# A change to a kernel

A Trainium2 kernel in raw Bass. Each change is traced through the code before it is run; then its result is given, and at the end why.

## The kernel

This version passes the check below. Parts that the changes do not touch are left out, as marked.

~~~python
from contextlib import ExitStack
import concourse.bass as bass
from concourse import mybir
F32 = mybir.dt.float32
F32R = mybir.dt.float32r
BF16 = mybir.dt.bfloat16
I32 = mybir.dt.int32
ALU = mybir.AluOpType
ACT = mybir.ActivationFunctionType
AX = mybir.AxisListType
ds = bass.ds
P = 128
LN_EPS = 1e-5
BIG = 1.0e30
def apart(eng, passed):
    eng.sem_inc(passed, 1)
class Tickets:
    def __init__(self, eng, sem, base=0):
        self.eng, self.sem, self.base, self.n = eng, sem, base, 0
    def done(self, ins):
        ins.then_inc(self.sem, 1)
        self.n += 1
        return self.n
    def need(self, ticket):
        self.eng.wait_ge(self.sem, self.base + ticket)
    def link(self, ins):
        self.need(self.done(ins))
def bass_two_layers(nc, x, W1, b1, W2, b2, W3, b3, Wr, Wg, Wu, Wd, WkT, WqT, WvT, WuT, kln_w, kln_b, qln_w, qln_b,
                    cent, ebias, Ws_up, Ws_down, W_up, W_down, out):
    B, L, D = x.shape
    T = B * L
    NT = T // P
    N = W2.shape[1]
    M1 = D + 2 * N
    E1, _, I1 = Wg.shape
    JC = -(-I1 // P)
    IP = JC * P
    K1 = 2
    SUB = 4
    NPIECE = NT // SUB
    REG = T + P
# ... lines 42 to 48 left out
    with ExitStack() as ctx:
        def sb(name, shape, dt):
            return ctx.enter_context(nc.sbuf_tensor(name, shape, dt))
        def sem(name):
            return ctx.enter_context(nc.semaphore(name))
        ps = ctx.enter_context(nc.psum_tensor("ps", [P, 8, 512], F32))
        bank = [ps[:, i, :] for i in range(8)]
        x_res = sb("x_res", [P, NT, D], F32)
        ident = sb("ident", [P, P], F32)
        eps_c = sb("eps_c", [P, 1], F32)
        RT = 2 * SUB
        NR = NT // RT
# ... lines 61 to 70 left out
        def sb1(name, shape, dt):
            return first.enter_context(nc.sbuf_tensor(name, shape, dt))
# ... lines 73 to 75 left out
        mva = sb1("mva", [P, RT, 2], F32)
        lnva = sb1("lnva", [P, RT], F32)
        rstda = sb1("rstda", [P, RT], F32)
        stb = sb1("stb", [P, RT, 6], F32)
        mvb = sb1("mvb", [P, RT, 2], F32)
# ... lines 81 to 87 stand in the diff
        trif = sb1("trif", [P, P], F32)
        zrow = sb1("zrow", [P, P], F32)
        wr_s = sb1("wr_s", [P, E1], F32)
        rev9 = sb1("rev9", [P, RT, E1], F32)
        off9 = sb1("off9", [P, E1], F32)
# ... lines 93 to 99 stand in the diff
        bcs = sb1("bcs", [P, RT], F32)
        lg = sb1("lg", [P, RT, E1], F32)
        r9 = sb1("r9", [P, 4, RT, E1], F32)
        r1 = sb1("r1", [P, 8, RT], F32)
        sel = sb1("sel", [P, RT, E1], BF16)
        pick = sb1("pick", [P, NT, K1, E1], F32)
        posf = sb1("posf", [P, NT, K1], F32)
        posi = sb1("posi", [P, 2, RT, K1], I32)
        base = sb1("base", [P, E1], F32)
        stg = sb1("stg", [P, E1 * I1], F32)
        stu = sb1("stu", [P, E1 * I1], F32)
        std = sb1("std", [P, E1 * JC * D], F32)
        wgh = sb1("wgh", [P, E1 * I1], F32R)
        wgl = sb1("wgl", [P, E1 * I1], F32R)
        wuh = sb1("wuh", [P, E1 * I1], F32R)
        wul = sb1("wul", [P, E1 * I1], F32R)
        wd2 = sb1("wd2", [P, E1 * JC, 2, D], F32R)
# ... lines 117 to 129 left out
        sp = mix.enter_context(nc.sbuf_tensor("sp", [P, 2, 3, SUB, D], F32))
# ... lines 131 to 147 left out
        def high(name, shape, dt):
            return ctx.enter_context(nc.sbuf_tensor(name, shape, dt, side="right"))
# ... lines 150 to 158 left out
        def sb2(name, shape, dt):
            return attn.enter_context(nc.sbuf_tensor(name, shape, dt))
        H = 16
        S = D // H
# ... lines 163 to 182 left out
        identb = sb2("identb", [P, P], BF16)
# ... lines 184 to 228 left out
        small_in = sem("small_in")
        wg_in, wu_in, wd_in = sem("wg_in"), sem("wu_in"), sem("wd_in")
        w_hi, w_lo = sem("w_hi"), sem("w_lo")
        consts = sem("consts")
        pool_own, dve_own, act_own = sem("pool_own"), sem("dve_own"), sem("act_own")
        dve_passed, pool_passed = sem("dve_passed"), sem("pool_passed")
        mv1, rs1, xn1, tr1, tc1, zz1, zc1, sp1 = (sem(n) for n in (
            "ln1_stats", "ln1_rstd", "ln1_out", "ln1_T", "ln1_T_copied", "mix_z", "mix_z_copied", "mix_softplus"))
        mv2, rs2, xn2, tr2, tc2, lg2, df2, ex2, sl2, rk2, ps2 = (sem(n) for n in (
            "ln2_stats", "ln2_rstd", "ln2_out", "ln2_T", "ln2_T_copied", "r1_logits", "r1_diff", "r1_exp",
            "r1_sel", "r1_rank", "r1_pos"))
        scat = [sem("scat0"), sem("scat1")]
# ... lines 241 to 258 left out
            "ln4_stats", "ln4_rstd", "ln4_out", "ln4_T", "ln4_T_copied", "x4_parts", "r2_logits", "r2_copied", "r2_exp",
            "r2_weights", "r2_T", "r2_done"))
        u_up, u_cw, u_sg, u_h, u_hh, u_hl, u_dn, u_oT, u_y, u_T = (sem(n) for n in (
# ... lines 262 to 268 stand in the diff
                             "qk_spread", "v_spread"))
        c_T, c_qT, c_kT, c_S1, c_mx, c_nm, c_T2, c_q2, c_S2, c_P, c_PV, c_OT, c_F1, c_F2, c_F3, c_F4, c_F5, c_F6 = (
            sem(n) for n in ("qk_T", "q_T_copied", "k_T_copied", "scores_q", "row_max", "max_spread", "q2_T", "q2_T_copied",
                             "scores_k", "probs", "pv", "pv_copied", "att_T", "att_norm", "att_T2", "att_T2_copied",
                             "att_proj", "x3"))
        R1 = I1 - (JC - 1) * P
        QU = E1 * I1 // (NPIECE // 2 - 1)
        QC = E1 * JC // (NPIECE // 2 - 1)
        stv = std[:, :].rearrange("p (e j d) -> p e j d", e=E1, j=JC)
        stc = std[:, :].rearrange("p (c d) -> p c d", d=D)
        wdf = wd2[:, :, :, :].rearrange("p c h d -> p (c h d)")
        ACT_1, ACT_2, DVE_1, DVE_2 = 5, 1, 22, 28
        SCATTERED = 16 * RT * K1
        DVE_S, DVE_D = 4, 19
        c_q2d, c_kz, c_T3 = sem("q2_T_copied_dve"), sem("k_T_spread"), sem("k_T")
        act_own2, dve_own2 = sem("act_own2"), sem("dve_own2")
        k_first = sem("first_k_rows")
        dve_ln = sem("dve_ln")
# ... lines 287 to 292 stand in the diff
        def z_of(s):
            return ps[:, 2 + 2 * s:4 + 2 * s, 0:2 * M1].rearrange("p b (a m) -> p b a m", a=2)
        def tiles_of(eng, tile):
# ... lines 296 to 322 left out
        def over_both(w, c):
            return w[:, c, :, :].rearrange("p h s -> p (h s)").unsqueeze(1).broadcast_to([P, 2, D])
        def turns(turn, eng):
            for i in range(-3, B):
                turn(i, i // 2, i % 2, 0 <= i < B, 1 <= i <= B, -1 <= i < B - 1, -2 <= i < B - 2, -3 <= i < B - 3, i < B - 4)
# ... lines 328 to 340 stand in the diff
                          Wd[:, (JC - 1) * P:I1, :].rearrange("e p d -> p e d")).then_inc(wd_in, 16)
            def load_block(b, u):
                src = sp_.value_load(blk_src[0:1, ds(b, 1)], min_val=0, max_val=(E1 - 1) * REG + T)
                sp_.dma_start(xb[:, u, :], xs[ds(src, P), :]).then_inc(xb_in[u], 16)
            for u in range(4):
                sp_.sem_inc(ys_out[u], 16)
            def store_block(b, u):
                sp_.wait_ge(yb_r, b + 1)
                sp_.dma_start(ys[ds(b * P, P), :], yb[:, u, :]).then_inc(ys_out[u], 16)
            sp_.wait_ge(tails, 1)
            for e in range(E1):
                first_row = sp_.value_load(tail[0:1, e:e + 1], min_val=0, max_val=(E1 - 1) * REG + T)
                sp_.dma_start(xs[ds(first_row, P), :], zrow[:, :]).then_inc(tails_in, 16)
            sp_.wait_ge(list_ready, 1)
            for s in range(2):
                sp_.wait_ge(scat[s], SCATTERED * (NR // 2))
            sp_.wait_ge(tails_in, 16 * E1)
            for b in range(4):
                load_block(b, b)
            for j, w in enumerate((WqT, WkT, WvT)):
                sp_.dma_start(wqkv[:, j * D:(j + 1) * D], w).then_inc(c_in, 16)
            sp_.dma_start(wuT[:, :], WuT).then_inc(c_in, 16)
            for j, w in enumerate((qln_w, kln_w, qln_b, kln_b)):
                sp_.dma_start(ln8[:, j, :], w.rearrange("(a n) -> a n", a=1).broadcast_to([P, S])).then_inc(c_in, 16)
            for b in range(4):
                sp_.wait_ge(xT_r, b + 1)
# ... lines 367 to 369 left out
            with sp_.Fori(1, NBLK // 4 - 1) as it:
                for u in range(4):
                    b = it * 4 + u
                    sp_.wait_ge(xT_r, b + 1)
# ... lines 374 to 377 left out
            for u in range(4):
                sp_.wait_ge(ys_out[u], 16 * (NBLK // 4 + 1))
            sp_.dma_start(shf[:, 0:F2], Ws_up).then_inc(sh_in, 16)
            sp_.dma_start(shf[0:F2, F2:F2 + D], Ws_down).then_inc(sh_in, 16)
            sp_.dma_start(cen_s[:, :], cent).then_inc(sh_in, 16)
            sp_.dma_start(ebi[:, :], ebias.rearrange("(a n) -> a n", a=1).broadcast_to([P, E2])).then_inc(sh_in, 16)
            PC = WC // D
            for c in range(NC):
                if c >= 2:
                    sp_.wait_ge(wd_done, c - 1)
                for q in range(PC):
                    pair = (c % (NC // 2)) * PC + q
                    dst = wst[:, c % 2, q * D:(q + 1) * D]
                    if c < NC // 2:
                        sp_.dma_start(dst.rearrange("p (two f) -> p two f", two=2),
                                      W_up[2 * pair:2 * pair + 2].rearrange("two d f -> d two f")).then_inc(w_in[c % 2], 16)
                    else:
                        sp_.dma_start(dst, W_down[2 * pair:2 * pair + 2].rearrange("two f d -> (two f) d")).then_inc(w_in[c % 2], 16)
            for p in range(2):
                sp_.sem_inc(o_out[p], 16)
            for t in range(T // TT):
                sp_.wait_ge(u_y, t + 1)
                sp_.dma_start(out_tok[:, t * SUB:(t + 1) * SUB, :], y4[:, t % 2, :, :]).then_inc(o_out[t % 2], 16)
            for p in range(2):
                sp_.wait_ge(o_out[p], 16 * ((T // TT) // 2 + 1))
        @block.gpsimd
        def _(pool):
            own = Tickets(pool, pool_own)
            own.done(pool.memset(ident[:, :], 0.0))
# ... lines 407 to 413 stand in the diff
                                         (prow[:, :], [[0, E1]], 1, 0), (iblk[:, :], [[1, NBLK]], 0, 0)):
                own.done(pool.iota(dst, pattern=pattern, base=b0, channel_multiplier=cm,
                                   allow_small_or_imprecise_dtypes=True))
            own.need(own.n)
            own.done(pool.affine_select(out=ident[:, :], in_=ident[:, :], compare_op=ALU.not_equal, fill=1.0,
                                        base=0, pattern=[[-1, P]], channel_multiplier=1))
# ... lines 420 to 431 stand in the diff
                        pool.indirect_dma_start(
                            out=xs, out_offset=bass.IndirectOffsetOnAxis(ap=posi[:, r % 2, j, c:c + 1], axis=0),
                            in_=xo[:, r % 2, j, :], in_offset=None).then_inc(scat[r % 2], 16)
            for r in range(NR):
                scatter_round(r)
            pool.wait_ge(tails, 1)
            pool.memset(hb[:, :, :], 0.0).then_inc(consts, 1)
            pool.wait_ge(gp_r, 1)
            pool.wait_ge(tails_in, 16 * E1)
            for s in range(2):
                pool.wait_ge(scat[s], SCATTERED * (NR // 2))
            own = Tickets(pool, pool_own, own.n)
            own.done(pool.memset(identb[:, :], 0.0))
            own.done(pool.memset(mskf[:, :, :], 0.0))
# ... lines 446 to 469 left out
            def gather(b, p):
# ... lines 471 to 476 left out
                for u in range(2):
                    for c in range(K1):
                        pool.indirect_dma_start(
                            out=yg[:, 2 * p + u, c, :], out_offset=None, in_=ys,
                            in_offset=bass.IndirectOffsetOnAxis(ap=gps[:, p, u * K1 + c:u * K1 + c + 1], axis=0),
# ... lines 482 to 484 left out
            def p1_pool(b, p):
                pool.wait_ge(c_rq, b + 1)
                if b == 0:
                    for made in (c_n, pool_w, c_wb):
                        pool.sem_inc(made, 1)
                for n, c in ((2, 0),) if b == 0 else ((1, 1), (2, 0)):
                    cols = slice(c * D, (c + 1) * D)
                    pool.tensor_tensor(heads4(nq[:, 0, :, :], c), heads4(zs[:, p, :, :], c),
                                       rq[:, :, c * H:(c + 1) * H].unsqueeze(3).broadcast_to([P, 2, H, S]),
                                       op=ALU.mult).then_inc(c_n, 1)
                    pool.wait_ge(c_n, b * 2 + n)
                    pool.tensor_tensor(nq[:, 1, :, cols], nq[:, 0, :, cols], over_both(lnw, c), op=ALU.mult).then_inc(pool_w, 1)
                    pool.wait_ge(pool_w, b * 2 + n)
                    pool.tensor_tensor(nq[:, 0, :, cols], nq[:, 1, :, cols], over_both(lnb, c), op=ALU.add).then_inc(c_wb, 1)
            def p1_low(b, p):
# ... lines 500 to 505 left out
                for n, dst, c, o in ((2, qs, 0, 2 * S),) if b == 0 else ((1, ks, 1, S), (2, qs, 0, 2 * S)):
                    pool.wait_ge(c_nh, b * 2 + n)
                    apart(pool, pool_passed)
                    pool.tensor_tensor(dst[:, p, :, :, o:o + S], heads4(nq[:, 0, :, :], c),
                                       dst[:, p, :, :, 0:S].bitcast(F32), op=ALU.subtract).then_inc(c_lo, 1)
# ... lines 511 to 516 left out
            def parts(c, p, loads):
# ... lines 518 to 522 left out
                pool.tensor_tensor(wl[:, ds(c * WC, WC)], wst[:, p, :], wh[:, ds(c * WC, WC)].bitcast(F32),
                                   op=ALU.subtract).then_inc(wd_done, 1)
            def shared_parts():
                pool.wait_ge(sh_in, 16 * 4)
                for rows_, cols in ((slice(0, P), slice(0, F2)), (slice(0, F2), slice(F2, F2 + D))):
                    pool.tensor_copy(shh[rows_, cols], shf[rows_, cols]).then_inc(sh_done, 1)
                pool.wait_ge(sh_done, 2)
                for rows_, cols in ((slice(0, P), slice(0, F2)), (slice(0, F2), slice(F2, F2 + D))):
                    pool.tensor_tensor(shl[rows_, cols], shf[rows_, cols], shh[rows_, cols].bitcast(F32),
                                       op=ALU.subtract).then_inc(sh_done, 1)
            def expert_rows():
                pool.tensor_tensor(id64[:, :], ident[:, 0:E2], ident[:, E2:2 * E2], op=ALU.add).then_inc(d_const, 1)
# ... lines 535 to 538 left out
                pool.tensor_copy(selr[:, :, :], id64[:, :].unsqueeze(2).broadcast_to([P, E2, F2])).then_inc(d_const, 1)
# ... lines 540 to 556 left out
            def pool_tile(t, p, before, N, S):
                for u in range(1, NU, 2):
                    pool.wait_ge(u_hh, t * NU + u + 1)
                    apart(pool, pool_passed)
                    pool.tensor_tensor(hl4[:, u % 3, :], h4[:, u % 3, :], hh4[:, u % 3, :].bitcast(F32),
                                       op=ALU.subtract).then_inc(u_hlp, 1)
            tiles_of(pool, pool_tile)
# ... lines 564 to 576 stand in the diff
            def rstd_of(own, bufs, ready, stats, n):
                m, l, r = bufs
                act.wait_ge(stats, n + 1)
                own.link(act.activation(l[:, :], m[:, :, 1], ACT.Ln, bias=eps_c[:, 0:1]))
                act.activation(r[:, :], l[:, :], ACT.Exp, scale=-0.5).then_inc(ready, 1)
            def copy_T(dst, first_bank, ready, made, n, s):
# ... lines 583 to 627 stand in the diff
                act.activation(xbh[:, v, :], bank[0][:, 0:D], ACT.Copy).then_inc(xh_r, 1)
            def silu(b, v):
                act.wait_ge(gu_r, b + 1)
                act.activation(sg[:, v, :], bank[4 + v][:, 0:I1], ACT.Silu).then_inc(sg_r, 1)
            def h_hi(b, v):
                act.wait_ge(hT_r, b + 1)
                act.activation(hh[:, v, :], bank[2 + v][:, 0:IP], ACT.Copy).then_inc(hh_r, 1)
# ... lines 635 to 654 left out
            act.activation(wqh[:, :], wqkv[:, :], ACT.Copy).then_inc(c_w, 1)
            act.wait_ge(c_w, 4)
            act.wait_ge(c_const, 1)
            def x4_rstd(n, p):
                act.wait_ge(d_mv, n + 1)
                act.activation(lnv[:, p, :], mv[:, p, :, 1], ACT.Ln, bias=eps_c[:, 0:1]).then_inc(act_d, 1)
                act.wait_ge(act_d, n + 1)
                act.activation(rstd[:, p, :], lnv[:, p, :], ACT.Exp, scale=-0.5).then_inc(d_rs, 1)
            def x4_T(n, p):
                act.wait_ge(d_T, n + 1)
                act.activation(xnT4[:, :, :].rearrange("p k t -> p (k t)"), x4_bank(n)[:, :], ACT.Copy).then_inc(d_Tc, 1)
            def x4_exp(n, p):
                act.wait_ge(d_afc, n + 1)
                act.activation(g4[:, 0, :, :], af[:, :, :], ACT.Exp, scale=-1.0).then_inc(d_ex, 1)
            def x4_weights(n, p):
                act.wait_ge(d_cT, n + 1)
                act.activation(cwT[:, p, :], x4_bank(n)[:, :], ACT.Copy).then_inc(d_cw, 1)
            def act_turn(i, half, p, E, F, M, P1, G, A):
                if i == -3:
                    act.preload_act_table_set(TABLE)
                b1, b2 = i + 1, i + 2
# ... lines 676 to 783 left out
            def out_copy4(t, p):
                act.wait_ge(u_dn, (t + 1) * NU)
                act.activation(oT4[:, :], bank[5 + 2 * p][:, :], ACT.Copy).then_inc(u_oT, 1)
            def act_tile(t, p, before, N, S):
                for u in range(NU):
# ... lines 789 to 793 left out
                    if u == 7 and before is None:
                        act.wait_ge(c_F3, B)
                        act.activation(ooT[:, :, :], bank[7][:, 0:2 * P].rearrange("p (u t) -> p u t", u=2),
                                       ACT.Copy).then_inc(c_F4, 1)
# ... lines 798 to 812 left out
        def _(dve):
# ... lines 814 to 833 left out
            def normed(dst, t0, m, r, scaled, n, ready):
                dve.wait_ge(scaled, n + 1)
                for j in range(RT):
                    ins = dve.tensor_scalar(dst[:, j // SUB, j % SUB:j % SUB + 1, :], x_res[:, t0 + j:t0 + j + 1, :], m[:, j, 0:1],
# ... lines 838 to 843 stand in the diff
                own1, own2 = Tickets(dve, dve_own, k * DVE_1), Tickets(dve, dve_own2, (k - 1) * DVE_2)
                r = k - 1
                t1, t2 = k * RT, (k - 1) * RT
                def chosen_row(c):
                    return lg[:, :, :] if c == 0 else r9[:, 2, :, :]
                def routed(op):
                    if two:
                        own2.need(own2.n)
                        own2.done(op())
                def logits():
                    if two:
                        dve.wait_ge(lg2, 2 * r + 2)
                        own2.done(dve.tensor_copy(
                            lg[:, :, :].rearrange("p (b k) e -> p b k e", b=2),
                            ps[:, 6:8, 0:16 * SUB].rearrange("p b (k e) -> p b k e", e=16)[:, :, :, 0:E1]))
# ... lines 859 to 872 left out
                def selected():
                    if two:
                        dve.tensor_tensor(r1[:, 3, :], r1[:, 1, :], r1[:, 0, :], op=ALU.subtract).then_inc(df2, 1)
# ... lines 876 to 878 left out
                def one_plus():
                    if two:
                        dve.wait_ge(ex2, r + 1)
# ... lines 882 to 888 left out
                def ranked():
                    if two:
                        dve.wait_ge(rk2, r + 1)
                        own2.done(dve.tensor_tensor(
                            r9[:, 3, :, :], bank[6][:, 16 * SUB:16 * SUB + RT * E1].rearrange("p (k e) -> p k e", e=E1),
                            base[:, :].unsqueeze(1).broadcast_to([P, RT, E1]), op=ALU.add))
                def counted():
                    routed(lambda: dve.tensor_tensor(base[:, :], bank[6][:, 16 * SUB + RT * E1:16 * SUB + (RT + 1) * E1], base[:, :],
                                                     op=ALU.add))
                r18 = r9[:, 0:2, :, :].rearrange("p a t e -> p (a t e)").rearrange("p (t c e) -> p t c e", c=K1, e=E1)
                def placed():
                    routed(lambda: dve.tensor_tensor(r18, r9[:, 3, :, :].unsqueeze(2).broadcast_to([P, RT, K1, E1]),
                                                     pick[:, t2:t2 + RT, :, :], op=ALU.mult))
                def positions():
                    routed(lambda: dve.tensor_reduce(posf[:, t2:t2 + RT, :], r18, axis=AX.X, op=ALU.add))
                def rows_of_lists():
                    if two:
                        if r >= 2:
                            dve.wait_ge(scat[r % 2], SCATTERED * (r // 2))
# ... lines 908 to 919 stand in the diff
                        own1.done(dve.tensor_tensor(bc[:, half, :].rearrange("p (b a) n -> p b a n", a=2),
                                                    z_of(s)[:, :, :, D:D + N],
                                                    zc[:, half, :].rearrange("p (b a) n -> p b a n", a=2), op=ALU.mult))
                        own1.need(own1.n)
                        own1.done(dve.tensor_reduce(bcs[:, half], bc[:, half, :], axis=AX.X, op=ALU.add))
                def softplus(s):
                    if one:
                        dve.wait_ge(sp1, 2 * k + s + 1)
                        inner(s)
                        for b in range(2):
                            ins = dve.scalar_tensor_tensor(sp[:, s, 1, 2 * b:2 * b + 2, :], z_of(s)[:, b, :, 0:D], 0.0,
                                                           sp[:, s, 0, 2 * b:2 * b + 2, :], ALU.max, ALU.add)
                        ins.then_inc(zc1, 1)
# ... lines 933 to 937 left out
                def added(s, j, made):
                    if one:
                        own1.need(made)
                        t = t1 + s * SUB + j
                        own1.done(dve.scalar_tensor_tensor(
                            x_res[:, t:t + 1, :], sp[:, s, 2, j:j + 1, :], bcs[:, s * SUB + j:s * SUB + j + 1],
                            x_res[:, t:t + 1, :], ALU.mult, ALU.add))
                if two:
                    dve.wait_ge(dve_own, k * DVE_1)
                    apart(dve, dve_passed)
                    round_stats(own2, t2, mv2, (stb, mvb))
                if one:
                    if k > 0:
# ... lines 951 to 962 stand in the diff
                ordered(0)
                first_of(0)
# ... lines 965 to 967 left out
                equal_top(1)
                ordered(1)
# ... lines 970 to 975 stand in the diff
                inverse()
                added(0, 0, made)
                added(0, 1, made)
# ... lines 979 to 995 stand in the diff
            own.link(dve.tensor_tensor(q9[:, 0, :], base[:, :], off9[:, :], op=ALU.subtract))
            own.done(dve.tensor_scalar(cnti[:, :], q9[:, 0, :], float(P - 1), None, ALU.add))
            own.link(dve.tensor_tensor(q9[:, 1, :], base[:, :], prow[:, :], op=ALU.add))
            dve.tensor_copy(tail[:, :], q9[:, 1, :]).then_inc(tails, 1)
            own.link(dve.tensor_single_scalar(cnti[:, :], cnti[:, :], 7, ALU.logical_shift_right))
            own.link(dve.tensor_copy(nblk[:, :], cnti[:, :]))
            own.link(dve.tensor_copy(bend[:, 0:1], nblk[:, 0:1]))
# ... lines 1003 to 1023 left out
            own.link(dve.tensor_scalar(bf[:, 2, :], bf[:, 2, :], -float((E1 - 1) * REG), float((E1 - 1) * REG),
                                       ALU.mult, ALU.add))
            own.link(dve.tensor_tensor(bf[:, 1, :], bf[:, 1, :], bf[:, 2, :], op=ALU.add))
            own.done(dve.tensor_copy(blk_e[:, :], bf[:, 0, :]))
            dve.tensor_copy(blk_src[:, :], bf[:, 1, :]).then_inc(list_ready, 1)
            pk = pick[:, :, :, :].rearrange("p t c e -> p (t c) e")
            own.link(dve.tensor_tensor(gp9[:, :, :], pk, q9[:, 2, :].unsqueeze(1).broadcast_to([P, NT * K1, E1]),
                                       op=ALU.mult))
# ... lines 1032 to 1037 stand in the diff
                                  op=ALU.subtract).then_inc(xl_r, 1)
            def h_of(b, v):
                dve.wait_ge(sg_r, b + 1)
                dve.tensor_tensor(hb[:, v, 0:I1], sg[:, v, :], bank[6 + v][:, 0:I1], op=ALU.mult).then_inc(h_r, 1)
            def h_lo(b, v, first):
# ... lines 1043 to 1045 left out
                dve.tensor_tensor(hl[:, v, :], bank[2 + v][:, 0:IP], hh[:, v, :].bitcast(F32),
                                  op=ALU.subtract).then_inc(hl_r, 1)
# ... lines 1048 to 1076 left out
            def add_rows(b, p, loads):
                for u in range(2):
                    dve.wait_ge(yg_in[2 * p + u], loads)
                for c in range(K1):
                    for u in range(2):
# ... lines 1082 to 1084 left out
                        dve.scalar_tensor_tensor(x_res[:, t, :], yg[:, 2 * p + u, c:c + 1, :], wgt[:, t, c],
                                                 x_res[:, t, :], ALU.mult, ALU.add).then_inc(x2_half if c == 0 else x2_r, 1)
# ... lines 1087 to 1098 left out
            scale = 1.0 / float(S) ** 0.5
# ... lines 1100 to 1110 left out
            def routing(n, p):
# ... lines 1112 to 1122 left out
                def low():
# ... lines 1124 to 1172 left out
            def first_keys():
                cols = slice(D, 2 * D)
# ... lines 1175 to 1185 left out
            def dve_turn(i, half, p, E, F, M, P1, G, A):
                b1, b2 = i + 1, i + 2
# ... lines 1188 to 1222 left out
                if G:
                    b3 = i + 3
# ... lines 1225 to 1283 left out
            def e_h(t, u):
# ... lines 1285 to 1288 left out
                dve.tensor_tensor(h4[:, u % 3, :], sg4[:, u % 3, :], bank[3 + u % 2][:, :], op=ALU.mult).then_inc(u_h, 1)
            def e_lo(t, u):
# ... lines 1291 to 1294 left out
                dve.tensor_tensor(hl4[r, u % 3, :], h4[r, u % 3, :], hh4[r, u % 3, :].bitcast(F32),
                                  op=ALU.subtract).then_inc(u_hl, 1)
            def result(t, p, stored=0):
# ... lines 1298 to 1300 left out
                dve.tensor_tensor(y4[:, p, :, :], bank[6][:, :].rearrange("p (k d) -> p k d", k=SUB),
                                  x_res[:, ds(t * SUB, SUB), :], op=ALU.add).then_inc(u_y, 1)
            def last_attended(u):
                if u in (1, 4):
# ... lines 1305 to 1308 left out
                    dve.tensor_tensor(oo[:, u // 4, :].rearrange("p (h s) -> p h s", h=H), o[:, :, 0:S],
                                      rc[:, u // 4, :].unsqueeze(2).broadcast_to([P, H, S]), op=ALU.mult).then_inc(c_F2, 1)
                if u == 10:
                    dve.wait_ge(c_F5, B)
                    t = slice(2 * B - 2, 2 * B)
                    dve.tensor_tensor(x_res[:, t, :], bank[7][:, 0:2 * D].rearrange("p (u d) -> p u d", u=2),
                                      x_res[:, t, :], op=ALU.add).then_inc(c_F6, 1)
# ... lines 1316 to 1330 left out
            tiles_of(dve, dve_tile)
            e_lo(T // TT - 1, NU - 1)
            result(T // TT - 1, 1, T // TT // 2 - 1)
# ... lines 1334 to 1369 stand in the diff
                    pe.matmul(o[:, 0:RT * E1], tri[:, :], sel[:, :, :].rearrange("p t e -> p (t e)"), start=True, stop=False,
                              skip_group_check=True)
                    for j in range(RT):
                        first, last = j + 1, RT + 1
                        ins = pe.matmul(o[:, first * E1:last * E1].rearrange("p (t e) -> p t e", e=E1), ones[:, :],
# ... lines 1375 to 1385 stand in the diff
                if b > 0:
                    pe.wait_ge(xl_r, b)
                pe.transpose(bank[0][:, 0:P], xb[:, u, :], ident[:, :]).then_inc(xT_r, 1)
            def expert_of(b):
                return pe.value_load(blk_e[0:1, b:b + 1], min_val=0, max_val=E1 - 1)
            def up(b, v, e):
                pe.wait_ge(xl_r, b + 1)
                for o, hi, lo in ((bank[4 + v], wgh, wgl), (bank[6 + v], wuh, wul)):
                    w = ds(e * I1, I1)
                    pe.matmul(o[:, 0:I1], xbh[:, v, :], hi[:, w], start=True, stop=False)
                    pe.matmul(o[:, 0:I1], xbh[:, v, :], lo[:, w], start=False, stop=False)
                    ins = pe.matmul(o[:, 0:I1], xbl[:, v, :], hi[:, w], start=False, stop=True)
                ins.then_inc(gu_r, 1)
            def h_T(b, v):
                pe.wait_ge(h_r, b + 1)
                for j in range(JC):
                    ins = pe.transpose(bank[2 + v][:, j * P:(j + 1) * P], hb[:, v, j * P:(j + 1) * P], ident[:, :])
# ... lines 1403 to 1408 stand in the diff
                for j in range(JC):
                    r = min(P, I1 - j * P)
                    both = wdf[0:r, ds(e * (JC * 2 * D) + j * 2 * D, 2 * D)]
                    hi = wdf[0:r, ds(e * (JC * 2 * D) + j * 2 * D, D)]
                    pe.matmul(o, hh[0:r, v, j * P:(j + 1) * P], both, start=j == 0, stop=j == JC - 1, skip_group_check=True)
                    ins = pe.matmul(o[:, 0:D], hl[0:r, v, j * P:(j + 1) * P], hi, start=False, stop=j == JC - 1,
# ... lines 1415 to 1422 stand in the diff
            for b in range(NBLK + 2):
                if b + 1 < NBLK:
# ... lines 1425 to 1453 left out
            def pe_turn(i, half, p, E, F, M, P1, G, A):
                b1, b2 = i + 1, i + 2
# ... lines 1456 to 1463 left out
                def scores_k(g):
                    if E:
# ... lines 1466 to 1471 left out
                        for c in range(2):
                            o = bank[c].rearrange("p (j k) -> p j k", j=2)
                            pe.matmul(o[:, :, 0:P], identb[:, :], msk[:, 1, 0:2, :], start=True, stop=False,
                                      skip_group_check=True)
                            for j in range(2):
                                pe.matmul(o[:, j, :], kz[:, p, g, 2 * c + j, 0:P], q2T[:, g, :], start=False, stop=True,
                                          skip_group_check=True)
# ... lines 1479 to 1485 left out
                def scores_q(g):
                    if M:
# ... lines 1488 to 1498 left out
                        for c in range(2):
                            o = bank[f + 1 + c].rearrange("p (j k) -> p j k", j=4)
                            pe.matmul(o[:, 1:4:2, :], identb[:, :], msk[:, 0, 0:2, :], start=True, stop=False,
                                      skip_group_check=True)
# ... lines 1503 to 1628 left out
            def e_up(t, p, u):
# ... lines 1630 to 1639 left out
                if u == 0:
                    o, hi, lo = bank[0][0:F2, :], shh[:, 0:F2], shl[:, 0:F2]
                else:
                    c = slice((u - 1) * P, u * P)
                    o, hi, lo = bank[u % 3][:, :], wh[:, c], wl[:, c]
# ... lines 1645 to 1653 left out
            def e_down(t, p, u):
# ... lines 1655 to 1657 left out
                if u == 0:
                    r, hi, lo = slice(0, F2), shh[0:F2, F2:F2 + D], shl[0:F2, F2:F2 + D]
                else:
                    c = slice(E2 * F2 + (u - 1) * D, E2 * F2 + u * D)
                    r, hi, lo = slice(0, P), wh[:, c], wl[:, c]
# ... lines 1663 to 1734 left out
    for i, (shape, dtype) in enumerate(_OUTS):
# ... lines 1736 to 1741 left out
~~~

## The check

Each version is built for the chip and then run in the instruction-level simulator with its race detector on. The run must end, and the outputs must be finite and agree with the reference within bounds. A version can fail by a data race, a semaphore race, a deadlock, NaN or inf, wrong values, a read of memory that it has not written, or a refusal by the build. The simulator fills memory that was never written with NaN and refuses most reads of bytes that still belong to an earlier tile. The race detector takes semaphore waits and drains, with what follows from them, as order. Queue order serves between TensorE's matmuls and transposes, except in the row-tile case below; on another engine it does not order a compute instruction's write after an earlier compute instruction's read, whatever the distance. It also counts as data races, when nothing orders them, two engines on one PSUM bank and 32-partition quadrant, reads included; two matmuls from different row tiles of one tiling mode into one bank and quadrant; and two Pool instructions in which different Q7 cores both read or both write the same 16 partitions, the cores being counted from each operand's start partition. A wait on an engine's compute instruction covers its earlier compute instructions. Most reads of SBUF or PSUM bytes last written under another tensor's name are refused, padding included.

## Change 1, to the kernel above

~~~diff
--- before.py
+++ after.py
@@ -81,7 +81,7 @@
         lnvb = sb1("lnvb", [P, RT], F32)
         rstdb = sb1("rstdb", [P, RT], F32)
         w123 = sb1("w123", [P, M1], F32)
-        bias = sb1("bias", [P, 2, M1], F32)
+        bias = sb1("bias", [P, M1], F32)
         tri = sb1("tri", [P, P], BF16)
         ones = sb1("ones", [P, P], BF16)
         row0 = sb1("row0", [P, P], F32)
@@ -93,7 +93,7 @@
         prow = sb1("prow", [P, E1], F32)
         iblk = sb1("iblk", [P, NBLK], F32)
         xn = sb1("xn", [P, 2, SUB, D], F32)
-        xm = sb1("xm", [P, 2, SUB, D], F32)
+        nba = sb1("nba", [P, RT], F32)
         xo = sb1("xo", [P, 2, RT, D], F32)
         bc = sb1("bc", [P, RT, N], F32)
         zc = sb1("zc", [P, RT, N], F32)
@@ -262,7 +262,7 @@
             "e_up", "e_weight", "e_silu", "e_h", "e_hh", "e_hl", "e_down", "e_outT", "e_y", "e_out_T"))
         c_in, c_const, c_w = sem("c_in"), sem("c_const"), sem("c_w")
         act_c, dve_c1, dve_cf = sem("act_c"), sem("dve_c1"), sem("dve_cf")
-        xo_r = sem("rows_copied")
+        nb1 = sem("ln1_bias")
         c_mv, c_rs, c_xn, c_xT, c_xh, c_xl, c_z, c_zs, c_cen, c_sq, c_vs, c_rq, c_n, c_wb, c_nh, c_lo, c_dup, c_vp = (
             sem(n) for n in ("ln3_stats", "ln3_rstd", "ln3_out", "ln3_T", "ln3_T_hi", "ln3_T_lo", "qkv", "qkv_copied",
                              "qk_centred", "qk_squares", "qk_vars", "qk_rstd", "qk_scaled", "qk_affine", "qk_hi", "qk_lo",
@@ -287,6 +287,14 @@
         pool_w, act_c2, dve_nm = sem("pool_w"), sem("act_c2"), sem("dve_nm")
         u_hlp = sem("e_hl_pool")
         pool_h, u_sg0 = sem("pool_h"), sem("e_silu_shared")
+        def weight_piece(piece):
+            third = piece % 3
+            if piece < 6:
+                cols = slice(third * QU, (third + 1) * QU)
+                src, hi, lo, arrived = ((stg, wgh, wgl, wg_in), (stu, wuh, wul, wu_in))[piece // 3]
+                return src[:, cols], hi[:, cols], lo[:, cols], arrived, 1
+            cols = slice(third * QC, (third + 1) * QC)
+            return stc[:, cols, :], wd2[:, cols, 0, :], wd2[:, cols, 1, :], wd_in, JC
         def rounds(turn):
             for k in range(NR + 1):
                 turn(k, k < NR, k > 0)
@@ -328,13 +336,15 @@
         block = ctx.enter_context(nc.Block())
         @block.sync
         def _(sp_):
-            for i in range(4):
-                n = NT // 4
+            def load_x(i):
+                n = NT // NR
                 sp_.dma_start(x_res[:, i * n:(i + 1) * n, :], x_tok[:, i * n:(i + 1) * n, :]).then_inc(x_in[i], 16)
-                if i == 0:
-                    sp_.wait_ge(small_in, 16 * 10)
-            for dst, src, arrived in ((stg, Wg, wg_in), (stu, Wu, wu_in)):
-                sp_.dma_start(dst[:, :].rearrange("p (e i) -> p e i", e=E1), src.rearrange("e d i -> d e i")).then_inc(arrived, 16)
+            load_x(0)
+            sp_.dma_start(stg[:, :].rearrange("p (e i) -> p e i", e=E1), Wg.rearrange("e d i -> d e i")).then_inc(wg_in, 16)
+            load_x(1)
+            sp_.dma_start(stu[:, :].rearrange("p (e i) -> p e i", e=E1), Wu.rearrange("e d i -> d e i")).then_inc(wu_in, 16)
+            load_x(2)
+            load_x(3)
             for j in range(JC - 1):
                 sp_.dma_start(stv[:, :, j, :], Wd[:, j * P:(j + 1) * P, :].rearrange("e p d -> p e d")).then_inc(wd_in, 16)
             sp_.dma_start(stv[0:R1, :, JC - 1, :],
@@ -407,7 +417,7 @@
             own.done(pool.memset(trif[:, :], 1.0))
             own.done(pool.memset(eps_c[:, :], LN_EPS))
             own.done(pool.memset(zrow[:, :], 0.0))
-            own.done(pool.memset(row0[:, :], 0.0))
+            own.done(pool.memset(row0[0:1, :], 1.0))
             own.done(pool.memset(ones[:, :], 1.0))
             for dst, pattern, cm, b0 in ((rev9[:, :, :], [[0, RT], [-1, E1]], 0, E1), (off9[:, :], [[REG, E1]], 0, 0),
                                          (base[:, :], [[REG, E1]], 0, 0),
@@ -420,12 +430,10 @@
             own.done(pool.affine_select(out=trif[:, :], in_=trif[:, :], compare_op=ALU.is_gt, fill=0.0,
                                         base=0, pattern=[[1, P]], channel_multiplier=-1))
             own.need(own.n)
-            own.done(pool.memset(row0[0:1, :], 1.0))
-            own.need(own.n)
             pool.tensor_copy(tri[:, :], trif[:, :]).then_inc(consts, 1)
             def scatter_round(r):
                 pool.wait_ge(ps2, r + 1)
-                pool.wait_ge(xo_r, 2 * r + 2)
+                pool.wait_ge(xn2, 2 * r + 2)
                 apart(pool, pool_passed)
                 for j in range(RT):
                     for c in range(K1):
@@ -564,13 +572,10 @@
         @block.scalar
         def _(act):
             TABLE = "natural_log_exp_and_others"
+            for o, src in ((0, b1), (D, b2), (D + N, b3)):
+                act.dma_start(bias[0:1, o:o + src.shape[0]], src.rearrange("(a n) -> a n", a=1)).then_inc(small_in, 16)
             for o, src in ((0, W1), (D, W2), (D + N, W3)):
                 act.dma_start(w123[:, o:o + src.shape[1]], src).then_inc(small_in, 16)
-            for r in range(2):
-                for o, src in ((0, b1), (D, b2), (D + N, b3)):
-                    n = src.shape[0]
-                    act.dma_start(bias[:, r, o:o + n],
-                                  src.rearrange("(a n) -> a n", a=1).broadcast_to([P, n])).then_inc(small_in, 16)
             act.dma_start(wr_s[:, :], Wr).then_inc(small_in, 16)
             act.preload_act_table_set(TABLE)
             act.wait_ge(consts, 1)
@@ -583,45 +588,61 @@
                 act.wait_ge(made, 2 * n + s + 1)
                 act.activation(dst[:, s, :, :].rearrange("p k d -> p (k d)"), bank[first_bank + s][:, :],
                                ACT.Copy).then_inc(ready, 1)
-            def w_high(k, arrived, n, src, hi):
+            def w_high(piece):
+                src, hi, _, arrived, n = weight_piece(piece)
                 act.wait_ge(arrived, 16 * n)
                 act.activation(hi, src, ACT.Copy).then_inc(w_hi, 1)
             def act_round(k, one, two):
                 own1, own2 = Tickets(act, act_own, k * ACT_1), Tickets(act, act_own2, (k - 1) * ACT_2)
                 r = k - 1
-                cols, chunks = slice(r * QU, r * QU + QU), slice(r * QC, r * QC + QC)
+                def scaled(s):
+                    for j in range(s * SUB, s * SUB + SUB):
+                        ins = act.activation(xn[:, s, j % SUB, :], x_res[:, k * RT + j, :], ACT.Identity,
+                                             scale=rstda[:, j:j + 1], bias=nba[:, j:j + 1])
+                    ins.then_inc(xn1, 1)
+                def softplus(s):
+                    act.wait_ge(zz1, 2 * k + s + 1)
+                    own1.link(act.activation(sp[:, s, 0, :, :].rearrange("p (b a) d -> p b a d", a=2), z_of(s)[:, :, :, 0:D],
+                                             ACT.Abs))
+                    act.activation(zc[:, s * SUB:(s + 1) * SUB, :].rearrange("p (b a) n -> p b a n", a=2),
+                                   z_of(s)[:, :, :, D + N:M1], ACT.Copy)
+                    own1.link(act.activation(sp[:, s, 1, :, :], sp[:, s, 0, :, :], ACT.Exp, scale=-1.0))
+                    act.activation(sp[:, s, 0, :, :], sp[:, s, 1, :, :], ACT.Ln, bias=1.0).then_inc(sp1, 1)
+                def second_weight():
+                    act.wait_ge(df2, r + 1)
+                    act.activation(r1[:, 4, :], r1[:, 3, :], ACT.Exp).then_inc(ex2, 1)
                 if two:
                     rstd_of(own2, (mvb, lnvb, rstdb), rs2, mv2, r)
                 if one:
                     rstd_of(own1, (mva, lnva, rstda), rs1, mv1, k)
+                if k == 0:
+                    w_high(0)
+                    w_high(1)
+                elif one:
+                    act.wait_ge(nb1, k)
+                    scaled(0)
                 if two:
                     copy_T(xmT, 6, tc2, tr2, r, 0)
                     copy_T(xmT, 6, tc2, tr2, r, 1)
                 if one:
+                    if two:
+                        scaled(1)
                     copy_T(xnT, 0, tc1, tr1, k, 0)
                     copy_T(xnT, 0, tc1, tr1, k, 1)
+                    softplus(0)
+                if two:
+                    second_weight()
                 if one:
-                    for s in range(2):
-                        act.wait_ge(zz1, 2 * k + s + 1)
-                        own1.link(act.activation(sp[:, s, 0, :, :].rearrange("p (b a) d -> p b a d", a=2), z_of(s)[:, :, :, 0:D],
-                                                 ACT.Abs))
-                        act.activation(zc[:, s * SUB:(s + 1) * SUB, :].rearrange("p (b a) n -> p b a n", a=2),
-                                       z_of(s)[:, :, :, D + N:M1], ACT.Copy)
-                        own1.link(act.activation(sp[:, s, 1, :, :], sp[:, s, 0, :, :], ACT.Exp, scale=-1.0))
-                        act.activation(sp[:, s, 0, :, :], sp[:, s, 1, :, :], ACT.Ln, bias=1.0).then_inc(sp1, 1)
+                    softplus(1)
                     assert own1.n == ACT_1, own1.n
                 if two:
-                    act.wait_ge(df2, r + 1)
-                    act.activation(r1[:, 4, :], r1[:, 3, :], ACT.Exp).then_inc(ex2, 1)
-                    if r >= 2:
-                        act.wait_ge(scat[r % 2], SCATTERED * (r // 2))
-                    for s in range(2):
-                        act.activation(xo[:, r % 2, s * SUB:(s + 1) * SUB, :], xm[:, s, :, :], ACT.Copy).then_inc(xo_r, 1)
                     assert own2.n == ACT_2, own2.n
-                if one and two:
-                    w_high(k, wg_in, 1, stg[:, cols], wgh[:, cols])
-                    w_high(k, wu_in, 1, stu[:, cols], wuh[:, cols])
-                    w_high(k, wd_in, JC, stc[:, chunks, :], wd2[:, chunks, 0, :])
+                if k == 0:
+                    for piece in range(2, 6):
+                        w_high(piece)
+                if k == 1:
+                    for piece in range(6, 9):
+                        w_high(piece)
             rounds(act_round)
             def x_hi(b, v):
                 act.wait_ge(xT_r, b + 1)
@@ -838,6 +859,10 @@
                                             r[:, j:j + 1], ALU.subtract, ALU.mult)
                     if j % SUB == SUB - 1:
                         ins.then_inc(ready, 1)
+            def w_low(piece):
+                src, hi, lo, _, _ = weight_piece(piece)
+                dve.wait_ge(w_hi, piece + 1)
+                dve.tensor_tensor(lo, src, hi.bitcast(F32), op=ALU.subtract).then_inc(w_lo, 1)
             def wide(v):
                 return v.unsqueeze(2).broadcast_to([P, RT, E1])
             def dve_round(k, one, two):
@@ -908,12 +933,6 @@
                         own2.need(own2.n)
                         apart(dve, dve_passed)
                         dve.tensor_copy(posi[:, r % 2, :, :], posf[:, t2:t2 + RT, :]).then_inc(ps2, 1)
-                        assert own2.n == DVE_2, own2.n
-                def w_low(src, hi, low, n):
-                    if k >= 2:
-                        dve.wait_ge(w_hi, (r - 1) * 3 + n + 1)
-                        dve.tensor_tensor(low, src, hi.bitcast(F32), op=ALU.subtract).then_inc(w_lo, 1)
-                cols, chunks = slice((r - 1) * QU, r * QU), slice((r - 1) * QC, r * QC)
                 def inner(s):
                     if one:
                         half = slice(s * SUB, (s + 1) * SUB)
@@ -951,12 +970,20 @@
                         dve.wait_ge(x_in[k], 16)
                     round_stats(own1, t1, mv1, (sta, mva))
                 if two:
-                    normed(xm, t2, mvb, rstdb, rs2, r, xn2)
-                if one:
+                    if r >= 2:
+                        dve.wait_ge(scat[r % 2], SCATTERED * (r // 2))
+                        apart(dve, dve_passed)
+                    normed(xo[:, r % 2, :, :].rearrange("p (s j) d -> p s j d", s=2), t2, mvb, rstdb, rs2, r, xn2)
+                if k == 0:
                     normed(xn, t1, mva, rstda, rs1, k, xn1)
-                w_low(stg[:, cols], wgh[:, cols], wgl[:, cols], 0)
-                w_low(stu[:, cols], wuh[:, cols], wul[:, cols], 1)
-                w_low(stc[:, chunks, :], wd2[:, chunks, 0, :], wd2[:, chunks, 1, :], 2)
+                    w_low(0)
+                    w_low(1)
+                elif one:
+                    dve.wait_ge(rs1, k + 1)
+                    dve.scalar_tensor_tensor(nba[:, :], mva[:, :, 0], -1.0, rstda[:, :], ALU.mult, ALU.mult).then_inc(nb1, 1)
+                if k == 1:
+                    for piece in range(2, 6):
+                        w_low(piece)
                 logits()
                 top(0)
                 equal_top(0)
@@ -970,6 +997,11 @@
                 first_of(1)
                 picked(1)
                 selected()
+                ranked()
+                counted()
+                placed()
+                positions()
+                rows_of_lists()
                 softplus(0)
                 one_plus()
                 made = times_x(0)
@@ -979,17 +1011,11 @@
                 both_weights()
                 added(0, 2, made)
                 added(0, 3, made)
-                ranked()
                 softplus(1)
-                counted()
                 made = times_x(1)
-                placed()
-                added(1, 0, made)
-                added(1, 1, made)
-                positions()
-                added(1, 2, made)
-                added(1, 3, made)
-                rows_of_lists()
+                for j in range(SUB):
+                    added(1, j, made)
+                assert not two or own2.n == DVE_2, own2.n
                 assert not one or own1.n == DVE_1, own1.n
             rounds(dve_round)
             own = Tickets(dve, dve_own2, NR * DVE_2)
@@ -1032,6 +1058,10 @@
             own.link(dve.tensor_reduce(gpf[:, :], gp9[:, :, :], axis=AX.X, op=ALU.add))
             own.link(dve.tensor_tensor(gpf[:, :], posf[:, :, :].rearrange("p t c -> p (t c)"), gpf[:, :], op=ALU.subtract))
             dve.tensor_copy(gpi[:, :], gpf[:, :]).then_inc(gp_r, 1)
+            for s in range(2):
+                dve.wait_ge(scat[s], SCATTERED * (NR // 2))
+            for piece in range(6, 9):
+                w_low(piece)
             def x_lo(b, v):
                 dve.wait_ge(xh_r, b + 1)
                 dve.tensor_tensor(xbl[:, v, :], bank[0][:, 0:D], xbh[:, v, :].bitcast(F32),
@@ -1334,36 +1364,47 @@
         @block.tensor
         def _(pe):
             pe.wait_ge(consts, 1)
-            def transposed(src, first_bank, s, made, n, done):
+            def transposed(rows_of, first_bank, s, made, n, done):
                 pe.wait_ge(made, 2 * n + s + 1)
                 for j in range(SUB):
-                    ins = pe.transpose(bank[first_bank + s][:, j * P:(j + 1) * P], src[:, s, j, :], ident[:, :])
+                    ins = pe.transpose(bank[first_bank + s][:, j * P:(j + 1) * P], rows_of(j), ident[:, :])
                 ins.then_inc(done, 1)
             def biases():
                 for b in range(4):
-                    pe.matmul(bank[2 + b][:, 0:2 * M1], row0[:, :], bias[:, :, :].rearrange("p a m -> p (a m)"),
-                              start=True, stop=False, skip_group_check=True)
+                    pe.matmul(bank[2 + b][:, 0:2 * M1].rearrange("p (a m) -> p a m", a=2), row0[0:1, :],
+                              bias[0:1, :].unsqueeze(1).broadcast_to([1, 2, M1]), start=True, stop=False, skip_group_check=True)
             def pe_round(k, one, two):
                 r = k - 1
-                if two:
-                    for s in range(2):
-                        transposed(xm, 6, s, xn2, r, tr2)
-                for s in range(2):
+                def turned_first(s):
                     if one:
-                        transposed(xn, 0, s, xn1, k, tr1)
+                        transposed(lambda j: xn[:, s, j, :], 0, s, xn1, k, tr1)
+                def turned_second(s):
+                    if two:
+                        transposed(lambda j: xo[:, r % 2, s * SUB + j, :], 6, s, xn2, r, tr2)
+                def logits(s):
                     if two:
                         pe.wait_ge(tc2, 2 * r + s + 1)
                         for j in range(SUB):
                             ins = pe.matmul(bank[6 + s][:, j * 16:j * 16 + E1], xmT[:, s, j, :], wr_s[:, :],
                                             start=True, stop=True)
                         ins.then_inc(lg2, 1)
-                for s in range(2):
+                def mixed(s):
                     if one:
                         pe.wait_ge(tc1, 2 * k + s + 1)
                         for j in range(SUB):
                             ins = pe.matmul(bank[2 + 2 * s + j // 2][:, (j % 2) * M1:(j % 2 + 1) * M1], xnT[:, s, j, :],
                                             w123[:, :], start=False, stop=True, skip_group_check=True)
                         ins.then_inc(zz1, 1)
+                turned_second(0)
+                turned_second(1)
+                turned_first(0)
+                logits(0)
+                logits(1)
+                turned_first(1)
+                if k == 0:
+                    pe.wait_ge(small_in, 16 * 7)
+                    biases()
+                mixed(0)
                 if two:
                     pe.wait_ge(sl2, r + 1)
                     o = bank[6][:, 16 * SUB:16 * SUB + (RT + 1) * E1]
@@ -1375,11 +1416,10 @@
                                         sel[:, j, :].unsqueeze(1).broadcast_to([P, last - first, E1]), start=False,
                                         stop=j == RT - 1, skip_group_check=True)
                     ins.then_inc(rk2, 1)
+                mixed(1)
                 if k + 1 < NR:
                     pe.wait_ge(zc1, 2 * k + 2)
                     biases()
-            pe.wait_ge(small_in, 16 * 10)
-            biases()
             rounds(pe_round)
             def x_T(b, u, loads):
                 pe.wait_ge(xb_in[u], 16 * loads)
@@ -1403,6 +1443,8 @@
                 ins.then_inc(hT_r, 1)
             def down(b, v, e):
                 pe.wait_ge(hl_r, b + 1)
+                if b == 0:
+                    pe.wait_ge(w_lo, 9)
                 if b > 0:
                     pe.wait_ge(yb_r, b)
                 o = bank[1][:, 0:2 * D]
@@ -1415,8 +1457,8 @@
                                     skip_group_check=True)
                 ins.then_inc(y_r, 1)
             pe.wait_ge(consts, 2)
-            pe.wait_ge(w_hi, 3 * (NR - 1))
-            pe.wait_ge(w_lo, 3 * (NR - 1))
+            pe.wait_ge(w_hi, 9)
+            pe.wait_ge(w_lo, 6)
             pe.wait_ge(list_ready, 1)
             x_T(0, 0, 1)
             expert = {0: expert_of(0)}
~~~

### Trace

1. Hunks in order.
- `bias` becomes `[P, M1]`; `xm` goes; `nba` `[P, RT]` arrives; semaphore `xo_r` is replaced by `nb1`.
- `weight_piece` maps pieces 0-8 onto thirds of `stg`, `stu` and `stc`.
- Sync interleaves four x loads with Wg and Wu, and drops its `small_in` wait.
- Pool sets only `row0[0:1]`, and the scatter waits on `xn2`.
- ACT loads 3 biases, 3 W and Wr; it makes `xn` for k>=1 and splits weights in rounds 0 and 1.
- DVE writes `xo` directly, makes `nba`, runs ranking before softplus, and puts the low parts of pieces 6-8 after the rounds.
- PE transposes from `xo`, uses a one-row bias matmul and a new order, and waits on `w_lo` 6, then 9.

2. Counts. Old `3 * (NR - 1)` against new 9 fits NR=4, hence NT=32 and NPIECE=8, so QU and QC are thirds. `load_x` with `NT // NR` = 8 tiles matches the x_in[k] rounds. `small_in` gets 3+3+1 = 7 increments of 16, and PE waits 16*7 at k=0 before `biases()` and `mixed(0)`. `Wr` is covered too, since its first use comes in round 1.

3. Is the one-row matmul legal and initialised? The stationary operand `row0[0:1, :]` and moving `bias[0:1, :]` broadcast to `[1, 2, M1]` share partition 0. The output is `[P, 2, M1]`, 2*M1 columns of one bank. The three DMAs fill 0:D, D:D+N and D+N:M1. The row0 memset is ticketed, `own.need(own.n)` precedes the `consts` increment, and PE waits on it. `start=True` clears the bank's bits in all four quadrants and then sets them over all 2*M1 columns, so `mixed` accumulates as intended. Both matmuls start at row 0. The value is 1*bias, as before.

4. Does ACT read `rstda` and `nba` in time? In round k>=1 ACT writes rstda with `rs1`; DVE waits `rs1` k+1, writes nba, increments `nb1`; ACT waits `nb1` k. k=1 needs 1, k=3 needs 3, and both are supplied. Scale rstd with bias -mean*rstd gives (x-mean)*rstd. The overwrite of nba in round k+1 follows DVE's wait on `sp1` 2k+2, which lies after `scaled(1)` on ACT. The overwrite of rstda follows ACT's own `tr1` wait, which descends through PE from `scaled(1)`'s `xn1`. Both write-after-read cases have semaphores, which the queue alone would not give.

5. `xn` and `xn1` have two writers. DVE makes both halves at k=0, with `xn1` 1 and 2. ACT's first write comes in round 1, after its waits on `tr1` 1 and 2 in round 0. For k=3, overwriting half 0 follows `tr1` 5. No wait can take an increment from the wrong engine, because ACT's come after DVE's through PE.

6. x_res: `added(0, 0)` overwrites a tile ACT reads in `scaled`. DVE first passes `sp1` 2k+1, and ACT issues both `scaled` calls before `softplus(0)`. `scaled(1)` sits under `if two`, which holds whenever k>=1 and one. The reads are therefore finished.

7. `xo` slots. r=0 and 1 use fresh slots. At r=2 DVE waits scat[0] >= 256, which is 16 transfers of 16; scatter 0 needs only `ps2` 1 and `xn2` 2, both past, so nothing cycles. At r=3 the same holds on scat[1]. Round 2's increments need `ps2` 3, which DVE gives later, so 256 has one meaning. PE's old reads precede `lg2`, on which DVE has waited. Pool waits `xn2` 2r+2, and each half's last `normed` instruction increments it. The view (s j) gives the row `s * SUB + j` that PE reads.

8. Can the new order deadlock at k=1? DVE makes `xn2` 1-2, then `nb1` 1, then w_low 2-5, whose `w_hi` 3-6 ACT finished at the end of round 0. ACT runs `scaled(0)`, both xmT copies, then `scaled(1)`. PE runs second transposes, first(0), logits, first(1), mixed(0). Every wait points to an earlier item. DVE reaches `ranked`, waiting `rk2`; PE needs `sl2`, issued before it, and `tc1` 3, which ACT gives before `softplus(0)`. ACT's `zz1` 3 comes from mixed(0), before the `sl2` wait. `ex2` needs `df2`, already given. At k=4 only the second stream runs and it closes likewise; k=0 needs `w_hi` 1-2, issued before ACT's copies.

9. PSUM. Bank 6 is next written by transposes after `xn2`, which follows DVE's `counted` on its queue. Banks 0-1 are reused after PE's `tc1` waits. Banks 2-5 get biases after `zc1` 2k+2, and at k=0 they are untouched. Rank matmuls in bank 6 follow `sl2`, after DVE's logits copy.

10. Tickets. ACT_1 is 1+2*2=5 and ACT_2 is 1. DVE's operations are moved, with none added or lost in own1 or own2, so 22 and 28 stand. `both_weights` is now last in the second stream; does the next round overwrite its inputs unwaited? `dve.wait_ge(dve_own, k * DVE_1)` opens the next round, and the ticket of `added(1, 3)` covers it. After round 4, `own.link` calls wait on later dve_own2 tickets. `placed` overwrites r9[0:2] after `rk2`, descended from `sl2`.

11. Weights. `w_hi` rises in piece order 0-8. Gate and up low parts are 6 pieces, waited before `up`. Down's low parts are pieces 6-8, and `down` waits `w_lo` 9 at b=0; DVE makes them before `x_lo`, so no cycle. wd_in gets JC increments of 16. The initialisation of std's padding rows is in unprinted lines, and ACT's first read of std stays at the end of round 1.

12. DVE now reads `std` after `list_ready` and `gp_r`. Meanwhile sync may load `xb`, `wqkv`, `wuT` and `ln8`, and Pool clears `identb` and `mskf`. Would those lie over `std`? Pool's waits on gp_r, tails_in and scat suggest reuse of early buffers. The allocation lines that fix the addresses are left out, and so is whether removing about 4.7 KB moves wgh under a later buffer. This stays open without a printed conflict.

13. Weighing: no printed line gives a failure. The riskiest traced access is ACT's read of x_res beside DVE's `added`, closed by the `sp1` wait in `softplus`. The residual danger is the late read of std racing with a later buffer over the same bytes. The forecast is a pass, with a data race as the alternative.

Verdict before the run: it passes the check (chance of passing: 66 in 100).

### Result

The version failed with a data race.

~~~text
RaceCondition: Single-core race (core 0)
READ(std) without proper synchronization with prior op WRITE(identb) which is Pool instruction #85, but this READ is only synchronized with Pool instructions through #19.
Prior Instruction I-807 :  PL Memset wait:S[scat1]>=512 out=[dt.bfloat16@identb_set:[[128, 128], [1, 128]]] mode=Const constant=0  update:S[pool_own]++1
Current Instruction I-5144 : DVE TensorTensor wait:S[w_hi]>=9 out=[dt.float32r@wd2_set+4736:[[6912, 128], [256, 9], [1, 128]]] in=[dt.float32@std_set+2304:[[3456, 128], [1, 1152]], dt.float32@wd2_set+4608:[[6912, 128], [256, 9], [1, 128]]] op=AluOpType.subtract  update:S[w_lo]++1
~~~

## Trying a fix

Step 12 left this open: `identb` lies over `std`. Pool's memset I-807 needs `gp_r`, but I-5144, `w_low(8)` (`w_hi` >= 9), follows that increment on DVE. The reads must precede both `list_ready` and `gp_r`; round 2 supplies that, since ACT gives `w_hi` 7-9 in round 1.

~~~diff
--- before.py
+++ after.py
@@ -985,4 +985,7 @@
                     for piece in range(2, 6):
                         w_low(piece)
+                if k == 2:
+                    for piece in range(6, 9):
+                        w_low(piece)
                 logits()
                 top(0)
@@ -1059,8 +1062,4 @@
             own.link(dve.tensor_tensor(gpf[:, :], posf[:, :, :].rearrange("p t c -> p (t c)"), gpf[:, :], op=ALU.subtract))
             dve.tensor_copy(gpi[:, :], gpf[:, :]).then_inc(gp_r, 1)
-            for s in range(2):
-                dve.wait_ge(scat[s], SCATTERED * (NR // 2))
-            for piece in range(6, 9):
-                w_low(piece)
             def x_lo(b, v):
                 dve.wait_ge(xh_r, b + 1)
~~~

All DVE reads of `std` now precede `list_ready` and `gp_r`, so Pool's waits cover them. ACT's `w_hi` 7-9 need nothing from DVE's round 2, so no cycle forms, and neither tickets nor space change. The removed `scat` waits guarded only the moved work; later block work descends from sync's own `scat` waits. The remaining risk is a second overlap from the shifted allocations, hidden behind this race, perhaps over the weights themselves. A pass is more likely. Chance of passing: 76 in 100.

The patched version failed with a data race.

~~~text
RaceCondition: Single-core race (core 0)
WRITE(wuT) without proper synchronization with prior op READ(wgh) which is PE instruction #185, but this WRITE is only synchronized with PE instructions through #180. The current op is SDMA packets on HWDGE queue of SP (qSPDynamicHW) engines 0,1,2,3,4,5,6,7,8,9,10,11,12,13,14,15 (#25 on engine 0).
Prior Instruction I-8374 :  PE Matmult out=[dt.float32@ps_set+2048:[[4096, 128], [1, 352]]] in=[dt.float32r@wgh_set:R[PE_tmp_8368][[3168, 128], [1, 352]], dt.float32r@xbl_set:[[256, 128], [1, 128]]] start_tensor_calc=False stop_tensor_calc=True tile_size=(128, 128) tile_position=(0, 0) 
[cut]
~~~

### A second try, on top of the first

The first fault is gone: neither `std` nor `identb` is named, and one that it hid shows. Sync's load of `wuT` (SP queue, #25 on engine 0) writes bytes of `wgh` that PE #185, I-8374, reads in `up`: bank 4, `xbl` against `wgh`. Sync issues that load after the first four `load_block` calls and waits for no expert matmul; the message is cut after I-8374. The change set this off by space. Dropping `xm` took 2*SUB*D floats, halving `bias` took M1, and `nba` gave back RT: 1024 + 160 - 8 = 1176 floats, 4704 bytes per partition. `wgh`, declared later, likely slid down under `wuT`. Waiting for all blocks would hold back later loads, so the repair restores both gaps where they arose, leaving every surviving address as before.

~~~diff
--- before.py
+++ after.py
@@ -83,4 +83,5 @@
         w123 = sb1("w123", [P, M1], F32)
         bias = sb1("bias", [P, M1], F32)
+        gap_b = sb1("gap_b", [P, M1], F32)
         tri = sb1("tri", [P, P], BF16)
         ones = sb1("ones", [P, P], BF16)
@@ -95,4 +96,5 @@
         xn = sb1("xn", [P, 2, SUB, D], F32)
         nba = sb1("nba", [P, RT], F32)
+        gap_x = sb1("gap_x", [P, 2 * SUB * D - RT], F32)
         xo = sb1("xo", [P, 2, RT, D], F32)
         bc = sb1("bc", [P, RT, N], F32)
~~~

`bias` with `gap_b` fills 2*M1 floats and `nba` with `gap_x` fills 2*SUB*D, so every later tensor returns to its address in the passing kernel, and `wgh` lies clear of `wuT` as it did there. The space total is the old one, so it fits. No order or count changes. The risk is an access moved by the change that meets a reused byte, or a later numerical fault not yet reached; both look less likely than a pass. Chance of passing: 88 in 100.

The patched version passed the check.

The run confirms that round 2 and the two gaps together cure both faults; neither gap, nor the removed `scat` waits, was tested alone, and the patched version was not run on a chip. It gives up the freed space and the late splitting. "1024 + 160 - 8 = 1176" guesses 160, since N is not printed; addresses are likewise inferred. "must precede both" goes beyond the first message: for `identb`, with Pool's waits as they are, it shows only that the reads must precede `gp_r`.

## Why change 1 failed

Two rules decide the case. A wait on an engine's compute instruction covers its earlier compute instructions, not its later ones: in the passing kernel `w_low` ran inside the rounds, before the `gp_r` increment that Pool waits for. Two engines that both wait for `scat` leave that wait independently.

The second rule concerns space. A load into other bytes that nothing orders after the last reads of a live buffer is safe only while their addresses are apart. Before the change the layout, not a semaphore, kept `wuT` off `wgh`; the gaps that restore the removed sizes ended that conflict.

A chip could be harmed: the Trainium skill's architecture page calls unsynchronised access by independent engines a real hazard. If the memset wins, DVE reads zeros where `identb` lies over `std` and there stores minus the high part as the low part. If the load of `wuT` wins, the expert matmul reads attention weights in place of its own (neither was run).

The trace in hindsight. Step 12 asked both right questions, `identb` over `std` and `wgh` under a later buffer, but left them "open without a printed conflict", and step 13 ranked a data race below a pass.

The printed Pool code made the first hint stronger: the memset of `identb` uses nothing that `gp_r` produces, yet it stands behind `pool.wait_ge(gp_r, 1)`. That wait makes sense as a guard over bytes that DVE read earlier. The question was then which DVE reads had moved past the increment, and the diff shows exactly `for piece in range(6, 9)`.

Step 11 tested the move only for `w_lo` counts and a cycle, not for the end of `std`'s life. Step 12's "about 4.7 KB" rests on an N that is not printed, but its worry about `wgh` proved real in the first try's run. That sync loads `wuT` with no wait for an expert matmul was printed; the addresses were not. Step 13's riskiest access, `x_res`, was not one of those reported. The traced counts of 256 and 9 hold.

To carry over. When reads of a staging buffer move later on their engine, find the semaphore that released its bytes for reuse and check that the moved reads still precede that increment, or that the reuse waits for something after them. Two engines that wait for the same third event are not ordered with each other by that event. When a change removes or shrinks a tensor, check also which live buffers slide under later ones that no semaphore holds back.
